# A change to a kernel

A Trainium2 kernel in raw Bass. Each change is traced through the code before it is run; then its result is given, and at the end why.

## The inputs

The reference program's inputs, by name, type and shape:

~~~text
x: float32 [32, 112, 512]
ctx_1024: float32 [32, 375, 256]
pos_1xS: int32 [1, 112]
mask_BxS_ik0: int32 [32, 112]
L0_xattn_W_mem: float32 [512, 256]
L0_xattn_W_gate: float32 [512, 1024]
L0_xattn_b_gate: float32 [512]
L0_xattn_norm_w: float32 [512]
L1_xattn_ln_in_w: float32 [512]
L1_xattn_ln_post_attn_w: float32 [512]
L1_xattn_ln_post_cross_w: float32 [512]
L1_xattn_v_qkv: float32 [512, 1536]
L1_xattn_l_qkv: float32 [512, 1536]
L1_xattn_v_dense: float32 [512, 512]
L1_xattn_l_dense: float32 [512, 512]
L1_xattn_cq_w: float32 [512, 256]
L1_xattn_ckv_w: float32 [256, 512]
L1_xattn_cdense_w: float32 [256, 512]
L1_xattn_v_gate: float32 [512, 1376]
L1_xattn_v_up: float32 [512, 1376]
L1_xattn_v_down: float32 [1376, 512]
L1_xattn_l_gate: float32 [512, 1376]
L1_xattn_l_up: float32 [512, 1376]
L1_xattn_l_down: float32 [1376, 512]
~~~

## The kernel

This version passes the check below. Parts that the changes do not touch are left out, as marked.

~~~python
from contextlib import ExitStack
import concourse.bass as bass
from concourse import mybir
F32 = mybir.dt.float32
F32R = mybir.dt.float32r
BF16 = mybir.dt.bfloat16
I32 = mybir.dt.int32
ALU = mybir.AluOpType
ACT = mybir.ActivationFunctionType
AX_X = mybir.AxisListType.X
P = 128
BATCHES, SEQ, DIM = 32, 112, 512
CTX, CDIM = 375, 256
NB = 4
GROUPS = BATCHES // NB
NT = NB * SEQ
KT = DIM // P
CT = CDIM // P
HEADS, HD = 16, 32
CHD = 16
QUADS = HEADS // 4
KC, NKC = 125, 3
CPAD = NB * CTX + 4
CEVEN = CTX + 1
# ... lines 25 to 30 left out
TILES = BATCHES * SEQ // TILE + 1
TB = TILE // P
TOKENS = BATCHES * SEQ
ID, COS, SIN = DIM, DIM + 4, DIM + 36
ROW = DIM + 68
SLOT_CONSTS = 52
RING = 8
# ... lines 38 to 57 left out
        self.sem, self.base = sem, base
# ... lines 59 to 62 left out
        self.sem, self.count = sem, 0
# ... lines 64 to 66 left out
    def now(self):
        return self.sem, self.count
def split_products(pe, out, w_hi, w_lo, x_hi, x_lo, start, stop):
    first = pe.matmul(out, w_hi, x_hi, start=start, stop=False)
    pe.matmul(out, w_hi, x_lo, start=False, stop=False)
    return first, pe.matmul(out, w_lo, x_hi, start=False, stop=stop)
def build_xattn(nc, x_t, mem_t, mem_n, mem_e, weights, e_weights, q_weights, w_gate_mem, w_mem, b_gate,
                norms, norm0_row, pos, rope_tables, identity_in, causal_in, head_masks, head_rows, mask_rows,
                slot_consts, before_in, rows, qkv, ctx_rows, h_rows, cq_rows, cd_rows, out_rows):
    with ExitStack() as ctx:
        def sb(name, shape, dt=F32):
            return ctx.enter_context(nc.sbuf_tensor(name, shape, dt))
        def sem(name):
            return ctx.enter_context(nc.semaphore(name))
        ps = ctx.enter_context(nc.psum_tensor("ps", [P, 8, 512], F32))
# ... lines 82 to 92 left out
        def rv(at, shape, parts=P):
            return part(r_arena, at, shape, parts)
        def fv(at, shape, parts=P):
            return part(f_arena, at, shape, parts)
        def both(at, shape):
            n = 1
            for s in shape:
                n *= s
            return rv(at, shape), rv(at + n, shape)
        w_raw = fv(0, (RING, 512))
        w_hi, w_lo = both(0, (RING, 512))
        ident, ident_b = sb("ident", [P, P]), sb("ident_b", [P, P], BF16)
        causal = sb("causal", [SEQ, NB, SEQ], BF16)
        norm_w, norm0 = sb("norm_w", [P, 4, KT]), sb("norm0", [P, DIM])
        gate_b, half_b = sb("gate_b", [P, KT]), sb("half_b", [P, KT])
        cmask, hmask, minus_half = sb("cmask", [P, 2]), sb("hmask", [P, QUADS]), sb("minus_half", [P, NB])
# ... lines 109 to 111 left out
        cos_sin = sb("cos_sin", [SEQ, 64])
# ... lines 113 to 120 left out
        def low(engine, out, source, high):
            return engine.tensor_tensor(out, source, high.bitcast(F32), ALU.subtract)
        w_loaded = [sem(f"w_loaded{i}") for i in range(RING)]
        w_hi_made, w_lo_made, product = sem("w_hi_made"), sem("w_lo_made"), sem("product")
        def ring_load(sp, m, row):
            if m >= RING:
                sp.wait_ge(w_lo_made, m - RING + 1)
            sp.dma_start(w_raw[:, m % RING, :], row).then_inc(w_loaded[m % RING], 16)
        def chunk_at(base, c):
            return weights[bass.ds(base + c, 1)].rearrange("o p f -> (o p) f")
        def ring_high(act, m):
            if m >= M_END:
                return
            act.wait_ge(w_loaded[m % RING], 16 * (m // RING + 1))
            if m >= RING + A_CHUNKS:
                act.wait_ge(product, m - RING - A_CHUNKS + 1)
            elif m >= RING:
                act.wait_ge(a_gate, KT * GROUPS)
            act.copy(w_hi[:, m % RING, :], w_raw[:, m % RING, :]).then_inc(w_hi_made, 1)
        def ring_low(pool, m):
# ... lines 141 to 143 left out
            low(pool, w_lo[:, m % RING, :], w_raw[:, m % RING, :], w_hi[:, m % RING, :]).then_inc(w_lo_made, 1)
        def ring_chunk(pe, m):
            pe.wait_ge(w_lo_made, m + 1)
            return w_hi[:, m % RING, :], w_lo[:, m % RING, :]
        a_gate = sem("a_gate")
# ... lines 149 to 158 stand in the diff
        pos_i, row_i = fv(17000, (SEQ,), SEQ).bitcast(I32), fv(17112, (SEQ,), SEQ).bitcast(I32)
        pos_f, pos_neg, row_f = (fv(at, (SEQ,), SEQ) for at in (17224, 17336, 17448))
        causal_raw = fv(17560, (NB, SEQ), SEQ)
        mask_sb = fv(18008, (2, BATCHES), SEQ).bitcast(I32)
# ... lines 163 to 186 stand in the diff
            for m in range(RING):
                ring_low(pool, m)
            pool.wait_ge(slots_made, 1)
            for n in range(TB):
                slot = bass.IndirectOffsetOnAxis(pad_slot[:, n:n + 1], 0)
                pool.indirect_dma_start(rows_flat, slot, tok[:, n, :], None).then_inc(pads_scattered, 16)
# ... lines 193 to 222 stand in the diff
            pe.wait_ge(tot_made, 1)
# ... lines 224 to 285 stand in the diff
        a_pt, a_pt_made, a_am, a_am_hi, a_am_lo = (sem(n) for n in ("a_pt", "a_pt_made", "a_am", "a_am_hi", "a_am_lo"))
        a_mc, a_mc_made, a_tanh, a_fused = (sem(n) for n in ("a_mc", "a_mc_made", "a_tanh", "a_fused"))
        a_turned, a_squared, a_mean, a_powered = sem("a_turned"), sem("a_squared"), sem("a_mean"), sem("a_powered")
        a_named, a_tok, a_scattered = sem("a_named"), sem("a_tok"), sem("a_scattered")
# ... lines 290 to 295 stand in the diff
        l_hi, l_lo = both(23424, (KT, NT))
        def turn_bank(b):
            return (6, 7, 4, 5)[b]
        def mc_bank(t):
            return (2, 3, 0, 1)[t]
# ... lines 301 to 317 stand in the diff
            load_x(1)
            for g in range(1, GROUPS):
                load_memory_t(g)
# ... lines 321 to 325 left out
        def a_pool(pool):
            for g in range(GROUPS + 1):
                if g:
                    for half in range(2):
                        b = slice(2 * half, 2 * half + 2)
                        pool.wait_ge(a_mean, 2 * (g - 1) + half + 1)
                        pool.tensor_tensor(a_rstd[:, b], a_ss[:, b], minus_half[0:SEQ, b], ALU.pow).then_inc(a_powered, 1)
                    for b in range(NB):
                        n = NB * (g - 1) + b
                        pool.wait_ge(a_tok, n + 1)
                        pool.indirect_dma_start(rows_flat, bass.IndirectOffsetOnAxis(slot_all[:, n:n + 1], 0),
# ... lines 337 to 372 stand in the diff
                        if t >= 2:
                            act.wait_ge(a_fused, KT * (g - 1) + t - 1)
                        act.activation(gate_t[:, t % 2, :], ps[:, 6 + t % 2, 0:NT], ACT.Tanh,
                                       bias=half_b[:, t:t + 1], scale=0.5).then_inc(a_tanh, 1)
                    if t in (0, 3) and g + 1 < GROUPS:
                        memory_high(g + 1, t // 3)
                if g < GROUPS:
                    for b in range(NB):
                        act.wait_ge(a_am, NB * g + b + 1)
                        act.copy(l_hi[:, CT:2 * CT, batch(b)], ps[:, b % 2, 0:CT * SEQ].rearrange(
                            "p (t s) -> p t s", t=CT)).then_inc(a_am_hi, 1)
                if g:
                    if g >= 2:
                        act.wait_ge(a_scattered, 16 * NB * (g - 1))
                    else:
                        act.wait_ge(pads_scattered, 16 * 3 * TB)
                    for b in range(NB):
                        act.wait_ge(a_turned, NB * (g - 1) + b + 1)
                        act.activation(tok[0:SEQ, b, 0:DIM], ps[0:SEQ, turn_bank(b), :], ACT.Square,
                                       scale=float(DIM) ** -0.5, accum_out=a_ss[:, b:b + 1]).then_inc(a_squared, 1)
                        if b == 1 and g + 1 < GROUPS:
                            x_high(g + 1)
                elif GROUPS > 1:
                    x_high(1)
                if g < GROUPS:
                    for t in range(KT):
# ... lines 399 to 401 left out
                        act.copy(mc[:, t, :], ps[:, mc_bank(t), 0:NT]).then_inc(a_mc_made, 1)
                if g + 1 < GROUPS:
                    u_high(g + 1)
        def a_pe(pe):
            def u(g):
                x_hi, x_lo = x_parts[g % 2]
                if g >= 2:
                    pe.wait_ge(a_tok, NB * (g - 2) + 2)
                for t in range(CT):
                    whi, wlo = ring_chunk(pe, C_U + t)
                    for k in range(KT):
                        pe.wait_ge(a_x_lo, KT * g + k + 1)
                        w = slice(k * P, (k + 1) * P)
                        _, last = split_products(pe, ps[:, 6 + t, 0:NT], whi[:, w], wlo[:, w], x_hi[:, k, :],
                                                 x_lo[:, k, :], k == 0, k == KT - 1)
# ... lines 417 to 426 stand in the diff
                    for b in range(NB):
                        m = slice(b * CTX, b * CTX + CEVEN)
                        _, last = split_products(pe, ps[0:SEQ, b, 0:CEVEN], l_hi[:, t, batch(b)], l_lo[:, t, batch(b)],
                                                 m_hi[:, t, m], m_lo[:, t, m], t == 0, t == CT - 1)
                        if t == CT - 1:
                            last.then_inc(a_s0, 1)
# ... lines 433 to 441 stand in the diff
                    for k in range(CT):
                        split_products(pe, out, wc_hi[:, k, w], wc_lo[:, k, w], l_hi[:, CT + k, :], l_lo[:, CT + k, :],
                                       k == 0, False)
                    whi, wlo = ring_chunk(pe, C_GATE + t)
                    for k in range(KT):
                        w = slice(k * P, (k + 1) * P)
                        _, last = split_products(pe, out, whi[:, w], wlo[:, w], x_hi[:, k, :], x_lo[:, k, :],
# ... lines 449 to 454 stand in the diff
                for c in range(NKC):
                    last = pe.transpose(ps[0:KC, 4 + b % 2, c * SEQ:(c + 1) * SEQ], p0[:, b, c * KC:(c + 1) * KC],
                                        ident[0:SEQ, 0:SEQ])
                last.then_inc(a_pt, 1)
            def attended(g, b):
                pe.wait_ge(a_pt_made, NB * g + b + 1)
                if b >= 2:
                    pe.wait_ge(a_am_lo, NB * g + b - 1)
                for t in range(CT):
                    for c in range(NKC):
                        last = pe.matmul(ps[:, b % 2, t * SEQ:(t + 1) * SEQ], memn[:, b * NKC + c, t * P:(t + 1) * P],
                                         pt0[:, b % 2, c * SEQ:(c + 1) * SEQ], start=c == 0, stop=c == NKC - 1)
                last.then_inc(a_am, 1)
            def turn(g):
                pe.wait_ge(a_fused, KT * (g + 1))
                if g + 1 < GROUPS:
                    pe.wait_ge(a_pt_made, NB * (g + 2))
                for b in range(NB):
                    for t in range(KT):
                        last = pe.transpose(ps[0:SEQ, turn_bank(b), t * P:(t + 1) * P], fused[:, t, batch(b)], ident[:])
                    last.then_inc(a_turned, 1)
            def context(g):
                pe.wait_ge(a_am_lo, NB * (g + 1))
                for t in range(KT):
                    whi, wlo = ring_chunk(pe, C_MC + t // 2)
                    for k in range(CT):
                        at = ((t % 2) * CT + k) * P
# ... lines 482 to 500 stand in the diff
                            transposed(g, b + 2)
                if g:
                    turn(g - 1)
                if g < GROUPS:
                    context(g)
                if g + 1 < GROUPS:
                    u(g + 1)
                    s0(g + 1)
        def a_dve(dve):
            def x_low(g):
                for t in range(KT):
                    dve.wait_ge(a_x_hi, KT * g + t + 1)
                    hi, lo = x_parts[g % 2]
                    low(dve, lo[:, t, :], x_in[g % 2][:, t, :], hi[:, t, :]).then_inc(a_x_lo, 1)
            def u_low(g):
                for t in range(CT):
                    dve.wait_ge(a_u_hi, CT * g + t + 1)
                    dve.scalar_tensor_tensor(l_lo[:, t, :], ps[:, 6 + t, 0:NT], float(DIM) ** -0.5,
                                             l_hi[:, t, :].bitcast(F32), ALU.mult, ALU.subtract).then_inc(a_u_lo, 1)
            def softmax(g):
                for b in range(NB + 1):
                    if b < NB:
                        dve.wait_ge(a_s0, NB * g + b + 1)
                        dve.tensor_reduce(a_max[:, b:b + 1], ps[0:SEQ, b, 0:CTX], AX_X, ALU.max,
                                          negate=True).then_inc(a_maxed, 1)
                    if b:
                        dve.wait_ge(a_exp, NB * g + b)
                        dve.reciprocal(a_rsum[:, b - 1:b], a_sum[:, b - 1:b]).then_inc(*d_steps.up())
                        dve.wait_ge(*d_steps.now())
                        dve.tensor_scalar(p0[:, b - 1, :], p0[:, b - 1, :], a_rsum[:, b - 1:b], None,
# ... lines 531 to 543 stand in the diff
                                             ALU.add, ALU.mult).then_inc(*d_steps.up())
                    dve.wait_ge(*d_steps.now())
                    dve.scalar_tensor_tensor(fused[:, t, :], gate_t[:, t % 2, :], 0.5, x_in[g % 2][:, t, :],
                                             ALU.mult, ALU.add).then_inc(a_fused, 1)
                if g + 2 < GROUPS:
                    memory_low(g + 2, 1)
            def attended(g, b):
                dve.wait_ge(a_pt, NB * g + b + 1)
                if b >= 2:
                    dve.wait_ge(a_am, NB * g + b - 1)
                dve.tensor_copy(pt0[:, b % 2, :], ps[0:KC, 4 + b % 2, 0:NKC * SEQ]).then_inc(a_pt_made, 1)
            def attended_low(g, b):
                dve.wait_ge(a_am_hi, NB * g + b + 1)
                low(dve, l_lo[:, CT:2 * CT, batch(b)], ps[:, b % 2, 0:CT * SEQ].rearrange("p (t s) -> p t s", t=CT),
                    l_hi[:, CT:2 * CT, batch(b)]).then_inc(a_am_lo, 1)
            def means(g, half):
                b = slice(2 * half, 2 * half + 2)
                dve.wait_ge(a_squared, NB * g + 2 * half + 2)
                dve.tensor_scalar(a_ss[:, b], a_ss[:, b], EPS, None, ALU.add).then_inc(a_mean, 1)
            def names(g):
                if g:
                    dve.wait_ge(a_scattered, 16 * NB * g)
                else:
                    dve.wait_ge(pads_scattered, 16 * 3 * TB)
                    dve.tensor_copy(tok[0:SEQ, :, COS:ROW], cos_sin[:].unsqueeze(1).to_broadcast(
                        [SEQ, NB, 64])).then_inc(*d_steps.up())
                dve.tensor_copy(tok[0:SEQ, :, ID].bitcast(I32), ids_all[:, NB * g:NB * g + NB]).then_inc(a_named, 1)
            def tokens(g, half):
# ... lines 572 to 574 left out
                for b in (2 * half, 2 * half + 1):
                    dve.scalar_tensor_tensor(tok[0:SEQ, b, 0:DIM], ps[0:SEQ, turn_bank(b), :], a_rstd[:, b:b + 1],
                                             norm0[0:SEQ, :], ALU.mult, ALU.mult).then_inc(a_tok, 1)
            for t in range(CT):
                dve.memset(m_hi[:, t, NB * CTX:CPAD].bitcast(F32), 0.0).then_inc(*d_steps.up())
# ... lines 580 to 599 stand in the diff
                            attended(g, b + 2)
                if g:
                    names(g - 1)
                    means(g - 1, 0)
                    if g + 1 < GROUPS:
                        x_low(g + 1)
                    means(g - 1, 1)
# ... lines 607 to 613 stand in the diff
        b_x_loaded = [sem(f"b_x_loaded{i}") for i in range(3)]
        b_squared, b_mean, b_powered, b_normed = sem("b_squared"), sem("b_mean"), sem("b_powered"), sem("b_normed")
# ... lines 616 to 620 left out
        b_parts = [both(8192 + 4096 * i, (KT, TILE)) for i in range(2)]
# ... lines 622 to 631 left out
        def b_sp(sp):
# ... lines 633 to 635 left out
            for c in range(RING):
                ring_load(sp, b_chunk(0, c), chunk_at(base, c))
# ... lines 638 to 670 left out
        def b_act(act):
# ... lines 672 to 678 left out
            def input_high(n, t):
                act.wait_ge(b_turned, KT * n + t + 1)
                act.activation(b_parts[n % 2][0][:, t, :], ps[:, b_turn_bank(n) + t, :], ACT.Copy,
                               scale=norm_w[:, 1, t:t + 1]).then_inc(b_hi, 1)
# ... lines 683 to 703 left out
        def b_pe(pe):
# ... lines 705 to 716 left out
            for n in range(TILES):
                x_hi, x_lo = b_parts[n % 2]
                for c in range(B_CHUNKS):
# ... lines 720 to 730 left out
                    for j in range(TB):
# ... lines 732 to 736 left out
                        _, last = split_products(pe, ps[:, b_bank(n, which) + j, :], x_hi[:, k, x], x_lo[:, k, x], whi, wlo,
                                                 k == 0, k == KT - 1)
                    last.then_inc(product, 1)
        def b_dve(dve):
# ... lines 741 to 748 left out
            def input_low(n):
                hi, lo = b_parts[n % 2]
                for t in range(KT):
                    dve.wait_ge(b_hi, KT * n + t + 1)
                    dve.scalar_tensor_tensor(lo[:, t, :], ps[:, b_turn_bank(n) + t, :], norm_w[:, 1, t:t + 1],
                                             hi[:, t, :].bitcast(F32),
                                             ALU.mult, ALU.subtract).then_inc(b_lo, 1)
# ... lines 756 to 831 left out
        def c_pool(pool):
# ... lines 833 to 836 left out
            for s in range(BATCHES + 2):
                if s >= 2:
                    store(s - 2)
                if 4 <= s < 4 + KT:
                    pool.wait_ge(e_w_hi_made, s - 3)
                    low(pool, e_w_lo[:, s - 4, :], e_w_raw[:, s - 4, :], e_w_hi[:, s - 4, :]).then_inc(e_w_lo_made, 1)
                if 8 <= s < 8 + CT:
                    pool.wait_ge(e_w_hi_made, s - 3)
                    low(pool, q_w_lo[:, s - 8, :], q_w_raw[:, s - 8, :], q_w_hi[:, s - 8, :]).then_inc(e_w_lo_made, 1)
                if 11 <= s < 11 + RING:
                    ring_low(pool, M_D + s - 11)
        def c_act(act):
            def queries(b):
                act.wait_ge(c_tq, b + 1)
                act.copy(c_q_t[b % 2], ps[:, 4, 0:NT].rearrange("p (t s) -> p t s", t=KT)).then_inc(c_q, 1)
                act.wait_ge(c_tk, b + 1)
                act.copy(c_k_t[b % 2], ps[:, 5, 0:NT].rearrange("p (t s) -> p t s", t=KT)).then_inc(c_k, 1)
# ... lines 854 to 1045 left out
        def d_pe(pe):
# ... lines 1047 to 1057 left out
            def dense(n, k):
# ... lines 1059 to 1063 left out
                for j in range(TB):
                    x = slice(j * P, (j + 1) * P)
                    _, last = split_products(pe, ps[:, j, :], hi[:, k, x], lo[:, k, x], whi, wlo, k == 0, k == KT - 1)
# ... lines 1067 to 1076 left out
            def queries(n):
                hi, lo = d_x_parts
                pe.wait_ge(*d_x_lo.at(KT * (n + 1)))
                for i in range(CT):
                    for j in (2 * i, 2 * i + 1):
                        x = slice(j * P, (j + 1) * P)
                        for k in range(KT):
                            w = slice((k % 2) * CDIM, (k % 2 + 1) * CDIM)
                            _, last = split_products(pe, ps[:, 4 + i, (j % 2) * CDIM:(j % 2 + 1) * CDIM], hi[:, k, x],
# ... lines 1086 to 1173 left out
        def e_pool(pool):
            def memory_low(b):
                pool.wait_ge(e_m_hi, b + 1)
                low(pool, e_m_parts[b % 2][1], e_m[b % 2], e_m_parts[b % 2][0]).then_inc(e_m_lo, 1)
# ... lines 1178 to 1190 left out
        def e_act(act):
            def memory_high(b):
                act.wait_ge(e_m_loaded[b % 2], 16 * (b // 2 + 1))
                if b >= 2:
                    act.wait_ge(e_v, b - 1)
                act.copy(e_m_parts[b % 2][0], e_m[b % 2]).then_inc(e_m_hi, 1)
# ... lines 1197 to 1246 left out
        def e_pe(pe):
            def keys(b):
                pe.wait_ge(e_m_lo, b + 1)
                hi, lo = e_m_parts[b % 2]
                for t in range(CT):
                    for k in range(CT):
                        w = slice((t * CT + k) * P, (t * CT + k + 1) * P)
                        _, last = split_products(pe, ps[:, 3 + t, 0:CEVEN], e_w_hi[:, 0, w], e_w_lo[:, 0, w],
# ... lines 1255 to 1260 left out
            def values(b):
# ... lines 1262 to 1264 left out
                for c in range(NKC):
                    m = slice(c * KC, (c + 1) * KC)
                    out = ps[0:KC, 5 + c // 2, (c % 2) * CDIM:(c % 2 + 1) * CDIM]
                    for k in range(CT):
                        w = slice(k * CDIM, (k + 1) * CDIM)
                        _, last = split_products(pe, out, hi[:, k, m], lo[:, k, m], e_w_hi[:, 1, w], e_w_lo[:, 1, w],
# ... lines 1271 to 1333 left out
            def dense(b):
                pe.wait_ge(e_c_lo, b + 1)
                for k in range(CT):
                    _, last = split_products(pe, ps[0:SEQ, 7, :], e_c_parts[0][:, k, :], e_c_parts[1][:, k, :],
# ... lines 1338 to 1374 left out
        def e_dve(dve):
# ... lines 1376 to 1394 left out
            def keys_queries_low(b):
# ... lines 1396 to 1399 left out
                for x in range(2):
                    dve.scalar_tensor_tensor(lo[:, :, x, :], ps[:, 3:5, CEVEN:CEVEN + SEQ], cmask[:, x:x + 1],
                                             hi[:, :, x, :].bitcast(F32), ALU.mult, ALU.subtract).then_inc(e_q_lo, 1)
            def values(b):
                dve.wait_ge(e_v, b + 1)
                dve.tensor_copy(e_cv[b % 3][:, 2, :, 0:CHD], ps[0:KC, 6, 0:CDIM].rearrange("p (h d) -> p h d", h=HEADS)).then_inc(
# ... lines 1406 to 1419 left out
            for s in range(BATCHES + 2):
# ... lines 1421 to 1430 left out
                if s >= 2:
                    dve.wait_ge(e_c_hi, s - 1)
                    low(dve, e_c_parts[1], ps[:, 7, 0:CT * SEQ].rearrange("p (t s) -> p t s", t=CT), e_c_parts[0]).then_inc(
# ... lines 1434 to 1513 left out
        def f_act(act):
# ... lines 1515 to 1527 left out
            def input_high(tile):
                for t in range(KT):
                    act.wait_ge(*f_turned.at(KT * tile + t + 1))
                    act.activation(fx_hi[:, t, :], ps[:, f_pair(tile, t // 2) + t % 2, :], ACT.Copy,
                                   scale=norm_w[:, 3, t:t + 1]).then_inc(f_hi_made.sem, 1)
            squares(0)
            input_high(0)
            for tile in range(TILES):
                for i in range(FT):
# ... lines 1537 to 1542 left out
                    act.copy(h_hi[:, n % 2, :], act_h[:, n % 2, :]).then_inc(f_h_hi, 1)
# ... lines 1544 to 1547 left out
        def f_pe(pe):
# ... lines 1549 to 1558 left out
            def gate_up(tile, i):
# ... lines 1560 to 1563 left out
                for up in range(2):
                    whi, wlo = ring_chunk(pe, f_glu(tile, i) + up)
                    for k in range(KT):
# ... lines 1567 to 1569 left out
                        _, last = split_products(pe, ps[:, f_pair(tile, 2 + i) + up, :], whi[:, w], wlo[:, w],
                                                 fx_hi[:, k, :], fx_lo[:, k, :], k == 0, k == KT - 1)
                    last.then_inc(product, 1)
            def project_down(tile, i):
# ... lines 1574 to 1578 left out
                for j in range(TB):
                    c = slice(j * P, (j + 1) * P)
                    _, last = split_products(pe, ps[:, j, :], h_hi[:, n % 2, c], h_lo[:, n % 2, c], whi, wlo,
# ... lines 1582 to 1596 left out
        def f_dve(dve):
# ... lines 1598 to 1605 left out
            def input_low(tile):
                for t in range(KT):
                    dve.wait_ge(*f_hi_made.at(KT * tile + t + 1))
                    dve.scalar_tensor_tensor(fx_lo[:, t, :], ps[:, f_pair(tile, t // 2) + t % 2, :], norm_w[:, 3, t:t + 1],
                                             fx_hi[:, t, :].bitcast(F32), ALU.mult, ALU.subtract).then_inc(f_lo_made.sem, 1)
# ... lines 1611 to 1622 left out
            for tile in range(TILES):
                for i in range(FT):
# ... lines 1625 to 1634 left out
                    low(dve, h_lo[:, s, :], act_h[:, s, :], h_hi[:, s, :]).then_inc(f_h_lo, 1)
# ... lines 1636 to 1640 left out
                    input_low(tile + 1)
                outputs(tile)
# ... lines 1643 to 1649 stand in the diff
            d_sp(sp)
            e_sp(sp)
            f_sp(sp)
        @block.gpsimd
        def _(pool):
# ... lines 1655 to 1662 left out
        def _(act):
# ... lines 1664 to 1667 left out
            d_act(act)
            e_act(act)
# ... lines 1670 to 1676 stand in the diff
            d_pe(pe)
            e_pe(pe)
# ... lines 1679 to 1685 stand in the diff
            d_dve(dve)
            e_dve(dve)
            f_dve(dve)
def kernel(**inputs):
# ... lines 1690 to 1704 left out
    w_mem, w_gate = w("W_mem", 0), w("W_gate", 0).T
# ... lines 1706 to 1723 left out
    weights = np.stack(chunks)
# ... lines 1725 to 1730 left out
    slot_consts = np.zeros((P, SLOT_CONSTS), np.float32)
# ... lines 1732 to 1734 left out
    before = np.zeros((SEQ, SEQ + BATCHES), np.float32)
# ... lines 1736 to 1741 left out
    after = np.triu(np.full((SEQ, SEQ), MASKED, np.float32), 1)
    causal = np.repeat(after[:, None, :], NB, 1)
    parity = np.equal.outer(np.arange(P) // CHD % 2, np.arange(2)) * float(CHD) ** -0.5
    head_rows = np.zeros((4, 2, HEADS, QUADS), np.float32)
# ... lines 1746 to 1757 left out
        "w_gate_mem": by_tile(w_gate[DIM:]),
        "w_mem": by_tile(w_mem),
# ... lines 1760 to 1784 left out
~~~

## The check

Each version is built for the chip and then run in the instruction-level simulator with its race detector on. The run must end, and the outputs must be finite and agree with the reference within bounds. A version can fail by a data race, a semaphore race, a deadlock, NaN or inf, wrong values, a read of memory that it has not written, or a refusal by the build. The simulator fills memory that was never written with NaN and refuses most reads of bytes that still belong to an earlier tile.

## Change 1, to the kernel above

~~~diff
--- before.py
+++ after.py
@@ -149,10 +149,10 @@
         const_loaded, setup_loaded = sem("const_loaded"), sem("setup_loaded")
         s_hi, s_lo, s_wc, wc_hi_made, wc_lo_made = (sem(n) for n in (
             "s_hi", "s_lo", "s_wc", "wc_hi_made", "wc_lo_made"))
-        s_pool, s_onehot, s_cs, cs_made = sem("s_pool"), sem("s_onehot"), sem("s_cs"), sem("cs_made")
+        s_pool, s_onehot, s_cs = sem("s_pool"), sem("s_onehot"), sem("s_cs")
         s_isv, s_tot, tot_made, s_rank, slots_made, pads_zeroed = (sem(n) for n in (
             "s_isv", "s_tot", "tot_made", "s_rank", "slots_made", "pads_zeroed"))
-        pads_scattered, act_ready = sem("pads_scattered"), sem("act_ready")
+        pads_scattered, act_ready, ranks_made = sem("pads_scattered"), sem("act_ready"), sem("ranks_made")
         d_steps = Steps(sem("dve_step"))
         wm_raw, wg_raw = fv(13752, (KT, CDIM)), fv(14776, (KT, DIM))
         table_sb, onehot = fv(16824, (64,), SEQ), fv(16888, (SEQ,), SEQ)
@@ -163,24 +163,19 @@
         consts, before_sb = fv(18072, (SLOT_CONSTS,)), fv(18124, (SEQ + BATCHES,), SEQ)
         ones_sb, is_pad_s, is_v_s = fv(18268, (P,), SEQ), fv(18396, (2, BATCHES), SEQ), fv(18460, (BATCHES,), SEQ)
         totals = fv(18492, (P,), BATCHES)
-        n_v, full, gap, n_less = (fv(18620 + i, (1,)) for i in range(4))
+        full, gap, n_less = (fv(18620 + i, (1,)) for i in range(3))
         tile_v, base_now = fv(18624, (TILES,)), fv(18632, (TILES,))
         rank_v, rank_l, rank_d = (fv(at, (BATCHES,), SEQ) for at in (18640, 18672, 18704))
         pad_m = fv(18736, (TB,))
-        wm_hi, wm_lo = rv(13824, (KT, CDIM)), rv(15616, (KT, CDIM))
-        wg_hi, wg_lo = both(23424, (KT, DIM))
+        wm_hi, wm_lo = rv(15872, (KT, CDIM)), rv(29056, (KT, CDIM))
+        wg_hi, wg_lo = rv(27008, (KT, DIM)), rv(13824, (KT, DIM))
         wc_hi, wc_lo = both(8192, (CT, DIM))
         tok = fv(18904, (NB, ROW))
-        loads = [(ident, identity_in), (norm_w, norms), (norm0, norm0_row), (gate_b, b_gate), (cmask, head_masks),
-                 (hmask, head_rows)]
-        setups = [(wm_raw, w_mem), (wg_raw, w_gate_mem), (table_sb, rope_tables), (causal_raw, causal_in),
-                  (pos_i, pos.broadcast_to([SEQ, SEQ])), (mask_sb, mask_rows), (consts, slot_consts),
-                  (before_sb, before_in)]
-        def setup_sp(sp):
-            for dst, src in setups:
-                sp.dma_start(dst, src).then_inc(setup_loaded, 16)
-            for dst, src in loads:
-                sp.dma_start(dst[:], src).then_inc(const_loaded, 16)
+        rank_sb, count_sb = fv(18744, (BATCHES,), SEQ), fv(18776, (1,))
+        loads = [(mask_sb, mask_rows), (consts, slot_consts), (before_sb, before_in), (table_sb, rope_tables),
+                 (pos_i, pos.broadcast_to([SEQ, SEQ])), (causal_raw, causal_in), (ident[:], identity_in),
+                 (norm_w[:], norms), (norm0[:], norm0_row), (gate_b[:], b_gate), (cmask[:], head_masks),
+                 (hmask[:], head_rows)]
         def setup_pool(pool):
             pool.memset(minus_half[:], -0.5).then_inc(s_pool, 1)
             pool.iota(row_i, pattern=[[0, SEQ]], base=0, channel_multiplier=1).then_inc(s_pool, 1)
@@ -193,30 +188,24 @@
                 pool.indirect_dma_start(ctx_flat, slot, tok[:, n, 0:DIM], None).then_inc(pads_scattered, 16)
                 pool.indirect_dma_start(cd_flat, slot, tok[:, n, 0:DIM], None).then_inc(pads_scattered, 16)
         def setup_act(act):
-            act.wait_ge(setup_loaded, 16 * len(setups))
+            for dst, src in loads:
+                act.dma_start(dst, src).then_inc(const_loaded, 16)
+        def setup_act_consts(act):
+            act.wait_ge(const_loaded, 16 * len(loads))
+            act.copy(causal[:], causal_raw).then_inc(act_ready, 1)
+            act.copy(ident_b[:], ident[:]).then_inc(act_ready, 1)
+            act.mul(half_b[:], gate_b[:], 0.5).then_inc(act_ready, 1)
+            act.wait_ge(act_ready, 3)
+        def setup_act_weights(act):
+            act.wait_ge(setup_loaded, 32)
             act.copy(wm_hi, wm_raw).then_inc(s_hi, 1)
             for k in range(KT):
                 act.copy(wg_hi[:, k, :], wg_raw[:, k, :]).then_inc(s_hi, 1)
-            act.copy(causal[:], causal_raw).then_inc(act_ready, 1)
-            act.wait_ge(const_loaded, 16 * len(loads))
-            act.copy(ident_b[:], ident[:]).then_inc(act_ready, 1)
-            act.mul(half_b[:], gate_b[:], 0.5).then_inc(act_ready, 1)
-            act.wait_ge(act_ready, 3)
         def setup_act_wc(act):
             for t in range(CT):
                 act.wait_ge(s_wc, t + 1)
-                act.copy(wc_hi[:, t, :], ps[:, t, :]).then_inc(wc_hi_made, 1)
+                act.copy(wc_hi[:, t, :], ps[:, 6 + t, :]).then_inc(wc_hi_made, 1)
         def setup_pe(pe):
-            pe.wait_ge(s_hi, KT + 1)
-            pe.wait_ge(s_lo, KT + 1)
-            for t in range(CT):
-                for k in range(KT):
-                    w = slice(t * P, (t + 1) * P)
-                    _, last = split_products(pe, ps[:, t, :], wm_hi[:, k, w], wm_lo[:, k, w],
-                                             wg_hi[:, k, :], wg_lo[:, k, :], k == 0, k == KT - 1)
-                last.then_inc(s_wc, 1)
-            pe.wait_ge(s_onehot, 1)
-            pe.matmul(ps[0:SEQ, 2, 0:64], onehot, table_sb, start=True, stop=True).then_inc(s_cs, 1)
             pe.wait_ge(s_isv, 1)
             pe.matmul(ps[0:BATCHES, 4, 0:P], is_v_s, ones_sb, start=True, stop=True).then_inc(s_tot, 1)
             pe.matmul(ps[0:SEQ, 5, 0:BATCHES], before_sb[:, 0:SEQ], is_v_s, start=True, stop=False)
@@ -224,62 +213,81 @@
             pe.matmul(ps[0:SEQ, 5, 0:BATCHES], totals[:, 0:SEQ], before_sb[0:BATCHES, SEQ:SEQ + BATCHES],
                       start=False, stop=True)
             pe.matmul(ps[:, 5, 64:65], totals, ones_sb[0:BATCHES, 0:1], start=True, stop=True).then_inc(s_rank, 1)
+            pe.wait_ge(s_onehot, 1)
+            pe.matmul(ps[0:SEQ, 4, 128:192], onehot, table_sb, start=True, stop=True).then_inc(s_cs, 1)
+        def setup_pe_wc(pe):
+            pe.wait_ge(s_hi, KT + 1)
+            pe.wait_ge(s_lo, KT + 1)
+            for t in range(CT):
+                for k in range(KT):
+                    w = slice(t * P, (t + 1) * P)
+                    _, last = split_products(pe, ps[:, 6 + t, :], wm_hi[:, k, w], wm_lo[:, k, w],
+                                             wg_hi[:, k, :], wg_lo[:, k, :], k == 0, k == KT - 1)
+                last.then_inc(s_wc, 1)
         def setup_dve(dve):
             def now(instruction):
                 instruction.then_inc(*d_steps.up())
                 dve.wait_ge(*d_steps.now())
-            dve.wait_ge(setup_loaded, 16 * len(setups))
-            dve.wait_ge(s_pool, 2)
+            dve.wait_ge(const_loaded, 16 * len(loads))
             now(dve.tensor_scalar(is_pad_s, mask_sb, 1, None, ALU.is_equal))
             now(dve.memset(ones_sb, 1.0))
             dve.tensor_tensor(is_v_s, is_pad_s[:, 0], is_pad_s[:, 1], ALU.mult).then_inc(s_isv, 1)
-            dve.wait_ge(s_hi, 1)
-            low(dve, wm_lo, wm_raw, wm_hi).then_inc(s_lo, 1)
-            for k in range(KT):
-                dve.wait_ge(s_hi, k + 2)
-                low(dve, wg_lo[:, k, :], wg_raw[:, k, :], wg_hi[:, k, :]).then_inc(s_lo, 1)
+            dve.wait_ge(s_pool, 2)
             now(dve.tensor_copy(row_f, row_i))
             now(dve.tensor_copy(pos_f, pos_i))
             now(dve.tensor_scalar(pos_neg, pos_f, 0.0, float(SEQ), ALU.is_lt, ALU.mult))
             now(dve.tensor_tensor(pos_f, pos_f, pos_neg, ALU.add))
             now(dve.tensor_scalar(pos_f, pos_f, 0.0, float(SEQ - 1), ALU.max, ALU.min))
             dve.tensor_tensor(onehot, pos_f, row_f, ALU.is_equal).then_inc(s_onehot, 1)
+        def setup_dve_total(dve):
+            dve.wait_ge(s_tot, 1)
+            dve.tensor_copy(totals, ps[0:BATCHES, 4, 0:P]).then_inc(tot_made, 1)
+        def setup_dve_ranks(dve):
+            dve.wait_ge(s_rank, 1)
+            dve.wait_ge(s_cs, 1)
+            dve.tensor_copy(rank_sb, ps[0:SEQ, 5, 0:BATCHES]).then_inc(ranks_made, 1)
+            dve.tensor_copy(count_sb, ps[:, 5, 64:65]).then_inc(ranks_made, 1)
+            dve.tensor_copy(cos_sin[:], ps[0:SEQ, 4, 128:192]).then_inc(ranks_made, 1)
+        def setup_dve_weights(dve):
+            dve.wait_ge(s_hi, 1)
+            low(dve, wm_lo, wm_raw, wm_hi).then_inc(s_lo, 1)
+            for k in range(KT):
+                dve.wait_ge(s_hi, k + 2)
+                low(dve, wg_lo[:, k, :], wg_raw[:, k, :], wg_hi[:, k, :]).then_inc(s_lo, 1)
+        def setup_dve_wc(dve):
+            for t in range(CT):
+                dve.wait_ge(wc_hi_made, t + 1)
+                low(dve, wc_lo[:, t, :], ps[:, 6 + t, :], wc_hi[:, t, :]).then_inc(wc_lo_made, 1)
         def setup_dve_slots(dve):
             def now(instruction):
                 instruction.then_inc(*d_steps.up())
                 dve.wait_ge(*d_steps.now())
-            dve.wait_ge(s_cs, 1)
-            dve.tensor_copy(cos_sin[:], ps[0:SEQ, 2, 0:64]).then_inc(cs_made, 1)
-            dve.wait_ge(s_tot, 1)
-            dve.tensor_copy(totals, ps[0:BATCHES, 4, 0:P]).then_inc(tot_made, 1)
-            for t in range(CT):
-                dve.wait_ge(wc_hi_made, t + 1)
-                low(dve, wc_lo[:, t, :], ps[:, t, :], wc_hi[:, t, :]).then_inc(wc_lo_made, 1)
-            dve.wait_ge(s_rank, 1)
-            now(dve.tensor_copy(n_v, ps[:, 5, 64:65]))
-            now(dve.tensor_scalar(tile_v, consts[:, 0:TILES], n_v, None, ALU.is_lt))
+            dve.wait_ge(ranks_made, 3)
+            now(dve.tensor_scalar(tile_v, consts[:, 0:TILES], count_sb, None, ALU.is_lt))
             for base, first, each in ((base_b, W_B, B_CHUNKS), (base_d, W_D, D_CHUNKS), (base_f, W_F, F_CHUNKS)):
                 now(dve.tensor_scalar(base_now, tile_v, -float(each), float(first + each), ALU.mult, ALU.add))
                 now(dve.tensor_copy(base[:], base_now))
             now(dve.tensor_reduce(full, tile_v, AX_X, ALU.add))
             now(dve.tensor_scalar(full, full, float(TILE), None, ALU.mult))
             ids = consts[0:SEQ, 20:20 + BATCHES]
-            now(dve.tensor_scalar(rank_v, ps[0:SEQ, 5, 0:BATCHES], 1.0, None, ALU.subtract))
-            now(dve.tensor_tensor(rank_l, ids, ps[0:SEQ, 5, 0:BATCHES], ALU.subtract))
+            now(dve.tensor_scalar(rank_v, rank_sb, 1.0, None, ALU.subtract))
+            now(dve.tensor_tensor(rank_l, ids, rank_sb, ALU.subtract))
             now(dve.tensor_scalar(rank_l, rank_l, full[0:SEQ], None, ALU.add))
             now(dve.tensor_tensor(rank_d, rank_v, rank_l, ALU.subtract))
             now(dve.tensor_tensor(rank_d, rank_d, is_v_s, ALU.mult))
             now(dve.tensor_tensor(slot_all[:], rank_d, rank_l, ALU.add))
             now(dve.tensor_copy(ids_all[:], ids))
             grid = consts[:, 8:8 + TB]
-            now(dve.tensor_tensor(gap, full, n_v, ALU.subtract))
-            now(dve.tensor_scalar(n_less, n_v, float(TOKENS), None, ALU.subtract))
+            now(dve.tensor_tensor(gap, full, count_sb, ALU.subtract))
+            now(dve.tensor_scalar(n_less, count_sb, float(TOKENS), None, ALU.subtract))
             now(dve.tensor_scalar(pad_m, grid, gap, None, ALU.is_lt))
             now(dve.tensor_scalar(pad_m, pad_m, n_less, float(TOKENS), ALU.mult, ALU.add))
             now(dve.tensor_tensor(pad_slot[:], pad_m, grid, ALU.add))
             now(dve.memset(tok, 0.0))
             dve.tensor_scalar(tok[:, :, ID].bitcast(I32), grid, float(TOKENS), None, ALU.add).then_inc(slots_made, 1)
-        a_x_loaded, a_mt_loaded, a_mn_loaded = sem("a_x_loaded"), sem("a_mt_loaded"), sem("a_mn_loaded")
+        a_x_loaded = [sem(f"a_x_loaded{i}") for i in range(2)]
+        a_mt_loaded, a_mn_loaded = sem("a_mt_loaded"), sem("a_mn_loaded")
+        a_mt_first = [sem(f"a_mt_first{t}") for t in range(CT)]
         a_x_hi, a_x_lo, a_m_hi, a_m_lo = sem("a_x_hi"), sem("a_x_lo"), sem("a_m_hi"), sem("a_m_lo")
         a_u, a_u_hi, a_u_lo = sem("a_u"), sem("a_u_hi"), sem("a_u_lo")
         a_s0, a_maxed, a_exp, a_p0 = sem("a_s0"), sem("a_maxed"), sem("a_exp"), sem("a_p0")
@@ -290,6 +298,7 @@
         x_in = [fv(4096 + 1792 * i, (KT, NT)) for i in range(2)]
         memt, memn = fv(7680, (NB * CTX,)), fv(9180, (NB * NKC, CDIM), KC)
         p0, pt0 = fv(12252, (NB, CTX), SEQ), fv(13752, (2, NKC * SEQ), KC)
+        memt_first = [memt, fv(12252, (NB * CTX,))]
         mc, gate_t, fused = fv(14424, (KT, NT)), fv(16216, (2, NT)), fv(17112, (KT, NT))
         x_parts = [both(10240 + 3584 * i, (KT, NT)) for i in range(2)]
         m_hi, m_lo = both(17408, (CT, CPAD))
@@ -301,17 +310,19 @@
         def a_sp(sp):
             def load_memory_t(g):
                 for t in range(CT):
-                    if CT * g + t:
-                        sp.wait_ge(a_m_lo, CT * g + t)
+                    sp.wait_ge(a_m_lo, CT * g + t)
                     sp.dma_start(memt, mem_t[g][:, t, :]).then_inc(a_mt_loaded, 16)
             def load_x(g):
-                sp.dma_start(x_in[g % 2], x_t[g]).then_inc(a_x_loaded, 16)
+                sp.dma_start(x_in[g % 2], x_t[g]).then_inc(a_x_loaded[g % 2], 16)
             def load_memory_n(g):
                 sp.dma_start(memn, mem_n[g]).then_inc(a_mn_loaded, 16)
+            ring_load(sp, 0, weights[0])
             load_x(0)
-            for c in range(CT):
-                ring_load(sp, c, weights[c])
-            load_memory_t(0)
+            ring_load(sp, 1, weights[1])
+            for t in range(CT):
+                sp.dma_start(memt_first[t], mem_t[0][:, t, :]).then_inc(a_mt_first[t], 16)
+            for dst, src in ((wm_raw, w_mem), (wg_raw, w_gate_mem)):
+                sp.dma_start(dst, src).then_inc(setup_loaded, 16)
             load_memory_n(0)
             for c in range(CT, A_CHUNKS):
                 ring_load(sp, c, weights[c])
@@ -337,36 +348,41 @@
                                                 tok[0:SEQ, b, :], None).then_inc(a_scattered, 16)
         def a_act(act):
             def x_high(g):
-                act.wait_ge(a_x_loaded, 16 * (g + 1))
+                act.wait_ge(a_x_loaded[g % 2], 16 * (g // 2 + 1))
                 if g >= 2:
                     act.wait_ge(a_gate, KT * (g - 1))
                 for t in range(KT):
                     act.copy(x_parts[g % 2][0][:, t, :], x_in[g % 2][:, t, :]).then_inc(a_x_hi, 1)
             def memory_high(g, t):
-                act.wait_ge(a_mt_loaded, 16 * (CT * g + t + 1))
                 if g:
+                    act.wait_ge(a_mt_loaded, 16 * (CT * (g - 1) + t + 1))
                     act.wait_ge(a_s0, NB * g)
-                act.copy(m_hi[:, t, 0:NB * CTX], memt).then_inc(a_m_hi, 1)
+                else:
+                    act.wait_ge(a_mt_first[t], 16)
+                act.copy(m_hi[:, t, 0:NB * CTX], memt if g else memt_first[t]).then_inc(a_m_hi, 1)
             def u_high(g):
                 for t in range(CT):
                     act.wait_ge(a_u, CT * g + t + 1)
                     act.activation(l_hi[:, t, :], ps[:, 6 + t, 0:NT], ACT.Copy,
                                    scale=float(DIM) ** -0.5).then_inc(a_u_hi, 1)
-            for m in range(CT):
-                ring_high(act, m)
+            ring_high(act, 0)
             x_high(0)
+            ring_high(act, 1)
             for t in range(CT):
                 memory_high(0, t)
-            for m in range(CT, RING):
-                ring_high(act, m)
-            setup_act_wc(act)
             u_high(0)
+            setup_act_weights(act)
+            setup_act_consts(act)
             for g in range(GROUPS + 1):
                 if g < GROUPS:
                     for b in range(NB):
                         act.wait_ge(a_maxed, NB * g + b + 1)
                         act.activation(p0[:, b, :], ps[0:SEQ, b, 0:CTX], ACT.Exp, bias=a_max[:, b:b + 1],
                                        accum_out=a_sum[:, b:b + 1]).then_inc(a_exp, 1)
+                if g == 0:
+                    for m in range(CT, RING):
+                        ring_high(act, m)
+                    setup_act_wc(act)
                 for t in range(KT):
                     if g:
                         act.wait_ge(a_gate, KT * (g - 1) + t + 1)
@@ -417,10 +433,7 @@
                     last.then_inc(a_u, 1)
             def s0(g):
                 pe.wait_ge(a_m_lo, CT * (g + 1))
-                if g == 0:
-                    pe.wait_ge(wc_lo_made, CT)
-                    pe.wait_ge(cs_made, 1)
-                else:
+                if g:
                     pe.wait_ge(a_mc_made, KT * g)
                 for t in range(CT):
                     pe.wait_ge(a_u_lo, CT * g + t + 1)
@@ -433,9 +446,14 @@
             def gate(g):
                 x_hi, x_lo = x_parts[g % 2]
                 pe.wait_ge(a_u_lo, CT * min(g + 2, GROUPS))
+                if g == 0:
+                    pe.wait_ge(wc_lo_made, CT)
                 if g == GROUPS - 1:
                     pe.wait_ge(a_tok, NB * g)
                 for t in range(KT):
+                    if t == KT - 1 and g + 1 < GROUPS:
+                        for b in range(2):
+                            transposed(g + 1, b)
                     if t >= 2:
                         pe.wait_ge(a_tanh, KT * g + t - 1)
                     out, w = ps[:, 6 + t % 2, 0:NT], slice(t * P, (t + 1) * P)
@@ -449,6 +467,10 @@
                                                  False, k == KT - 1)
                     last.then_inc(a_gate, 1)
             def transposed(g, b):
+                if g >= 2 and b == 0:
+                    pe.wait_ge(a_tok, NB * (g - 1))
+                if g == 0 and b == 0:
+                    pe.wait_ge(ranks_made, 3)
                 pe.wait_ge(a_p0, NB * g + b + 1)
                 if b >= 2:
                     pe.wait_ge(a_pt_made, NB * g + b - 1)
@@ -482,19 +504,19 @@
                         _, last = split_products(pe, ps[:, mc_bank(t), 0:NT], whi[:, at:at + P], wlo[:, at:at + P],
                                                  l_hi[:, CT + k, :], l_lo[:, CT + k, :], k == 0, k == CT - 1)
                     last.then_inc(a_mc, 1)
+            u(0)
+            setup_pe(pe)
+            s0(0)
+            setup_pe_wc(pe)
             pe.wait_ge(const_loaded, 16 * len(loads))
-            u(0)
-            s0(0)
-            pe.wait_ge(slots_made, 1)
             for g in range(GROUPS + 1):
                 if g:
                     gate(g - 1)
                 if g < GROUPS:
-                    if g >= 2:
-                        pe.wait_ge(a_tok, NB * (g - 1))
                     pe.wait_ge(a_mn_loaded, 16 * (g + 1))
-                    transposed(g, 0)
-                    transposed(g, 1)
+                    if g == 0:
+                        transposed(g, 0)
+                        transposed(g, 1)
                     for b in range(NB):
                         attended(g, b)
                         if b + 2 < NB:
@@ -531,13 +553,16 @@
                                           ALU.mult).then_inc(a_p0, 1)
             def memory_low(g, t):
                 dve.wait_ge(a_m_hi, CT * g + t + 1)
-                low(dve, m_lo[:, t, 0:NB * CTX], memt, m_hi[:, t, 0:NB * CTX]).then_inc(a_m_lo, 1)
+                low(dve, m_lo[:, t, 0:NB * CTX], memt if g else memt_first[t], m_hi[:, t, 0:NB * CTX]).then_inc(a_m_lo, 1)
             def gated(g):
                 if g:
                     dve.wait_ge(a_turned, NB * g)
                 for t in range(KT):
                     if t == 1 and g + 2 < GROUPS:
                         memory_low(g + 2, 0)
+                    if t == KT - 1 and g + 1 < GROUPS:
+                        for b in range(2):
+                            attended(g + 1, b)
                     dve.wait_ge(a_mc_made, KT * g + t + 1)
                     dve.wait_ge(a_tanh, KT * g + t + 1)
                     dve.scalar_tensor_tensor(gate_t[:, t % 2, :], gate_t[:, t % 2, :], 1.0, mc[:, t, :],
@@ -580,20 +605,22 @@
                 dve.memset(m_lo[:, t, NB * CTX:CPAD].bitcast(F32), 0.0).then_inc(*d_steps.up())
             dve.wait_ge(*d_steps.now())
             x_low(0)
+            setup_dve(dve)
             for t in range(CT):
                 memory_low(0, t)
-            setup_dve_slots(dve)
             u_low(0)
+            setup_dve_total(dve)
+            setup_dve_weights(dve)
             softmax(0)
+            setup_dve_ranks(dve)
+            setup_dve_wc(dve)
             for g in range(GROUPS + 1):
                 if g:
                     gated(g - 1)
                 else:
-                    for t in range(CT):
-                        memory_low(1, t)
+                    attended(0, 0)
+                    attended(0, 1)
                 if g < GROUPS:
-                    attended(g, 0)
-                    attended(g, 1)
                     for b in range(NB):
                         attended_low(g, b)
                         if b + 2 < NB:
@@ -607,7 +634,10 @@
                     tokens(g - 1, 0)
                     tokens(g - 1, 1)
                 else:
+                    for t in range(CT):
+                        memory_low(1, t)
                     x_low(1)
+                    setup_dve_slots(dve)
                 if g + 1 < GROUPS:
                     u_low(g + 1)
                     softmax(g + 1)
@@ -1643,7 +1673,6 @@
         block = ctx.enter_context(nc.Block())
         @block.sync
         def _(sp):
-            setup_sp(sp)
             a_sp(sp)
             b_sp(sp)
             c_sp(sp)
@@ -1670,7 +1699,6 @@
             f_act(act)
         @block.tensor
         def _(pe):
-            setup_pe(pe)
             a_pe(pe)
             b_pe(pe)
             c_pe(pe)
@@ -1679,7 +1707,6 @@
             f_pe(pe)
         @block.vector
         def _(dve):
-            setup_dve(dve)
             a_dve(dve)
             b_dve(dve)
             c_dve(dve)
~~~

### Trace

1. Hunks in order.
- Semaphores: `cs_made` goes and `ranks_made` comes.
- Arena views: `n_v` goes; `rank_sb`, `count_sb` and a new `loads` list come; `wm_*` and `wg_*` move in `r_arena`; `setup_sp` goes.
- ACT issues `loads`, and its setup splits into consts and weights. The W_c product moves from banks 0,1 to 6,7.
- PE setup splits in two; cos/sin moves to bank 4 columns 128:192.
- DVE setup splits into `setup_dve`, `_total`, `_ranks`, `_weights`, `_wc` and `_slots`.
- `a_x_loaded` becomes two semaphores, `a_mt_first` is new, and `memt_first[1]` lies at f 12252.
- SP: new load order. `load_memory_t` now serves g >= 1 only.
- ACT loop order, PE `s0`/`gate`/`transposed` and main loop, DVE `gated` and main loop: reordered. `memory_low(1, t)` moves below the attention of group 0.

2. f_arena overlaps. `memt_first[1]` covers 12252 to 13752, which is `p0`. Could Exp overwrite it too early? Exp waits `a_maxed`, which follows `a_s0`, and `s0(0)` begins with `pe.wait_ge(a_m_lo, CT * (g + 1))`, so both halves have been read. `wm_raw` (13752 to 14776) lies under `pt0`. `attended(0, 0)` waits `a_pt`, and PE reaches the transposes only after `setup_pe_wc` waits `s_lo` 5. `rank_sb` 18744 to 18776 and `count_sb` at 18776 end before `tok` at 18904. These close.

3. r_arena. `wg_lo` is 13824 to 15872 and `wm_hi` 15872 to 16896, inside `x_parts[1]` (13824 to 17408). `wg_hi` is 27008 to 29056, after `l_lo` ends at 27008. `wm_lo` ends at 30080. The arena's size is in left-out lines, so this space cannot be totalled. `x_high(1)` comes after ACT's `a_am_hi` copies, hence after `setup_pe_wc`, so that overlap closes.

4. PSUM. `u(0)` uses banks 6 and 7, `setup_pe` 4 and 5, `s0(0)` 0 to 3, `setup_pe_wc` 6 and 7. Can W_c overwrite u before it is read? `s0(0)` waits `a_u_lo` for both tiles, so the readers are done. Bank 4 is written a second time (cos/sin) only after `pe.wait_ge(tot_made, 1)`, which is DVE's read of the totals. The Trainium skill's PSUM page says a start clears bits over a bank, not data. The bank 5 group is complete before the count matmul starts, so the count's start harms nothing. `transposed(0, 0)` waits `ranks_made` 3 before it writes bank 4, and `transposed(0, 1)`, which writes bank 5, follows it on PE. That closes.

5. Startup waits. SP loads ring 0, x(0), ring 1, both first memory tiles and the weights with no wait. ACT makes `w_hi` 0 and 1, `x_high(0)` and `memory_high(0, 0..1)`, the last on `a_mt_first[t]` 16. DVE does `x_low(0)`, then `setup_dve`, where `const_loaded` 192 comes from 12 DMAs in `setup_act`. The call sites of `setup_act` and `setup_pool` are left out and outside the diff. `memory_low(0, 0..1)` brings `a_m_lo` to 2. PE runs `u(0)`, ACT `u_high(0)`, DVE `u_low(0)`, PE `setup_pe` with `tot_made` from DVE. DVE's `setup_dve_weights` needs `s_hi` 5, which ACT gives before its first Exp. The softmax exchange of `a_maxed` and `a_exp` then proceeds. This part runs.

6. Middle of g = 0 on ACT. After the four Exps come `ring_high` 2 to 7 and `setup_act_wc`, which needs `s_wc` 1 and 2 from `setup_pe_wc`. PE is there after `s0(0)`, and `s_hi`, `s_lo` are at 5. Then comes `for t in range(KT):`. With g = 0 its `if g:` body is skipped, but `if t in (0, 3) and g + 1 < GROUPS: memory_high(g + 1, t // 3)` is not; GROUPS is 32 / 4 = 8.
- t = 0: `memory_high(1, 0)` waits `a_mt_loaded` 16 * (2 * 0 + 0 + 1) = 16 and `a_s0` 4. SP issues that load after `sp.wait_ge(a_m_lo, 2)`, which is met. ACT passes and `a_m_hi` becomes 3.
- t = 3: `memory_high(1, 1)` waits `a_mt_loaded` 32.

7. Who brings `a_mt_loaded` to 32? Group 0 now increments `a_mt_first`, so only `load_memory_t` with g >= 1 counts. Its second DMA, g = 1, t = 1, comes after `sp.wait_ge(a_m_lo, CT * g + t)`, that is 3. `a_m_lo` is 2 from `memory_low(0, 0..1)`. The third increment is DVE's `memory_low(1, 0)`. The DMA reuses the single `memt` buffer, so the wait is genuine.

8. Where does DVE run `memory_low(1, 0)`? After `setup_dve_wc`, with g = 0, DVE does `attended(0, 0)` and `attended(0, 1)`, then
`for b in range(NB): attended_low(g, b)`,
and only then the second `else:` with `memory_low(1, t)`. The removed lines had it before the first `attended`. PE supplies `a_pt` 1 and 2, so both `attended` calls pass. `attended_low(0, 0)` opens with `dve.wait_ge(a_am_hi, 1)`.

9. Who raises `a_am_hi`? Only ACT's `act.copy(l_hi[:, CT:2 * CT, batch(b)], ...)`, in the `if g < GROUPS:` block that follows the whole t loop. ACT is still at t = 3 in that loop. Could `memory_low(1, 0)` come from elsewhere? `gated` calls `memory_low(g + 2, ...)`, so tile group 2 at the earliest, and it runs in DVE's g = 1 trip. It does not help.

10. The cycle is then: ACT at `memory_high(1, 1)` waits for `a_mt_loaded` 32; SP waits for `a_m_lo` 3; DVE waits in `attended_low(0, 0)` for `a_am_hi` 1; that increment is behind ACT's wait. The Trainium skill's PSUM page states that ScalarE and VectorE queues are strict FIFO, so neither can step past its wait. PE stops in `attended(0, 2)`, since `a_pt_made` stays at 2. Pool waits on `slots_made`, which is behind the same DVE block.

11. Remaining places. The PE and DVE hoists of `transposed(g + 1, 0..1)` and `attended(g + 1, 0..1)` into t = 3 match in order, but are not reached. Splitting `a_x_loaded` by parity gives targets 16 * (g // 2 + 1), which is consistent.

12. Ranking. The four-step cycle of steps 6 to 10 holds on every schedule, in the first trip of the group loop. No unordered access was found before it. The unseen arena size is the only earlier risk. The forecast is a hang.

Verdict before the run: it deadlocks (chance of passing: 2 in 100).

### Result

The version deadlocked.

~~~text
DeadlockException: Deadlock detected!
simulate(): machine quiescent with 6 timeline(s) still parked — deadlock:
  Core 0: DVE waits for ACT, ACT waits for SP, SP waits for DVE.
  Core 0: DVE is stuck at I-28870 (TensorTensor, kernel.py:122): a_am_hi (Sem152) is 0 and must be >= 1. ACT I-5688 (TensorCopy, kernel.py:398) would add 1, but comes 2 instructions after I-5685, where ACT is stuck; 31 more instructions would add to it.
  Core 0: ACT is stuck at I-5685 (EventSemaphore, just before kernel.py:362): a_mt_loaded (Sem134) is 16 and must be >= 32. SP I-70 (DMACopy, kernel.py:314) would add 16, but SP is stuck at it; 12 more instructions would add to it.
  Core 0: SP is stuck at I-70 (DMACopy, kernel.py:314): a_m_lo (Sem141) is 2 and must be >= 3. DVE I-28884 (TensorTensor, kernel.py:122) would add 1, but comes 8 instructions after I-28870, where DVE is stuck; 13 more instructions would add to it.
  Core 0: PL is stuck at I-3815 (RegisterMove, just before kernel.py:187): slots_made (Sem126) is 0 and must be >= 1. DVE I-28940 (TensorScalarPtr, kernel.py:287) would add 1, but comes 36 instructions after I-28870, where DVE is stuck.
  Core 0: PE is stuck at I-9682 (EventSemaphore, just before kernel.py:487): a_pt_made (Sem150) is 2 and must be >= 3. DVE I-28873 (TensorCopy, kernel.py:579) would add 1, but comes 2 instructions after I-28870, where DVE is stuck; 29 more instructions would add to it.
~~~

## Trying a fix

Steps 6 to 10 found this: ACT's `memory_high(1, 1)` lacks `a_mt_loaded` 32 (16 reached), SP lacks `a_m_lo` 3 (2 reached), and DVE's `attended_low(0, 0)` lacks `a_am_hi` 1. `memory_low(1, t)` must precede `attended_low`; after `attended(0, 1)`, group 0's attention still comes first.

~~~diff
--- before.py
+++ after.py
@@ -621,4 +621,6 @@
                     attended(0, 0)
                     attended(0, 1)
+                    for t in range(CT):
+                        memory_low(1, t)
                 if g < GROUPS:
                     for b in range(NB):
@@ -635,6 +637,4 @@
                     tokens(g - 1, 1)
                 else:
-                    for t in range(CT):
-                        memory_low(1, t)
                     x_low(1)
                     setup_dve_slots(dve)
~~~

DVE's `memory_low(1, 0)` now needs only `a_m_hi` 3, which ACT gives before its stuck wait; `a_m_lo` 3 frees SP, then ACT, then `a_am_hi`. Overwriting `m_lo` is safe because `memory_high` waits `a_s0` 4. No count or space changes. The remaining risk is a fault hidden behind the hang, in the hoisted transposes, the late slots or the reused arenas; their waits match in the printed code, but SP's loop is partly left out. Chance of passing: 88 in 100.

The patched version passed the check.

The run confirms that the order was the fault; the patched version was not run on a chip. The patch cures it and keeps every wait. "`memory_low(1, t)` must precede `attended_low`" is too wide: only t = 0 has to, as long as ACT's order stays. Moving t = 1 as well adds order and gives up that part of the change. Moving ACT's `memory_high(1, 1)` behind the `a_am_hi` copies in trip 0 would also break the cycle. Both alternatives are read from the printed code.

## Why change 1 failed

Each engine's stream keeps program order, and the increment that a wait needs must stand behind no wait that itself depends on that wait; this comes from the code. The Trainium skill makes ScalarE and VectorE queues strict FIFO and lists unsatisfiable semaphore waits as a cause of hangs, so a chip would hang too. Before the change DVE ran both `memory_low(1, t)` before its first `attended`.

The trace in hindsight. Steps 6 to 9 decided it, and step 10 closed the cycle, with PE and Pool stalled as the message has them. One small slip: step 12 says "The four-step cycle"; step 10 and the message give three waits, ACT, SP and DVE. Step 3 left the arena size open because its lines are left out; the program was built and simulated, so space did not refuse it. Step 5's call sites of `setup_act` and `setup_pool` are likewise unprinted; the run got past that startup. The patched version passed, so the check found no second fault behind the hang, and the hoisted transposes of step 11, now reached, raised none.

To carry over. When a block that frees a single shared buffer is moved later on one engine, check that no wait now ahead of it needs an increment that another engine issues only after the next load of that buffer.
